# Transformer block: adapted attention, shared feed-forward expert and routed mixture of experts

A Trainium2 kernel in raw Bass, and a series of changes to it. Each change is traced through the code, then its result is given.

The kernel runs three stages in turn, each with one instruction program per engine and its own semaphores. `stage_attention` walks 8 blocks of 512 tokens, overlaps projections with the attention of the previous block, and stores `x1`, `xf` and the transposed `xfT` to DRAM. `stage_shared` splits each block of `xfT` into a high and a low part, runs 11 steps of the shared expert with three-term matmuls, adds the gated result to `x1`, and lets the pool queue scatter routed pairs into `table`. `stage_experts` gathers rows tile by tile through that table, runs one expert per tile and scatters the results with an accumulating DMA into `out`. Double buffers are picked by parity, and most hand-overs are waits on a count computed from the block, unit or tile index.

## The inputs

The reference program's inputs, by name, type and shape:

~~~text
x: float32 [64, 64, 512]
itok_B_0_6: int32 [64]
itok_B_1_198: int32 [64]
L0_cond_W: float32 [512, 512]
L0_cond_A: float32 [8, 16, 512]
L0_cond_Bm: float32 [8, 512, 16]
L0_cond_scalings: float32 [8]
L0_attn_Wq: float32 [512, 512]
L0_attn_Wk: float32 [512, 512]
L0_attn_Wv: float32 [512, 512]
L0_attn_Wo: float32 [512, 512]
L0_cond2_weights: float32 [200, 64, 64]
L0_ffn_gate_w: float32 [8, 512]
L0_ffn_expert_fc1: float32 [8, 352, 512]
L0_ffn_expert_fc2: float32 [8, 352, 512]
L0_ffn_expert_proj: float32 [8, 512, 352]
L0_ffn_shared_fc1: float32 [1408, 512]
L0_ffn_shared_fc2: float32 [1408, 512]
L0_ffn_shared_proj: float32 [512, 1408]
L0_ffn_shared_gate_w: float32 [1, 512]
~~~

## The kernel

This version passes the check below. Parts that the changes do not touch are left out, as marked.

~~~python
from contextlib import ExitStack
import concourse.bass as bass
from concourse import mybir
P = 128
F32 = mybir.dt.float32
F32R = mybir.dt.float32r
I32 = mybir.dt.int32
ALU = mybir.AluOpType
ACT = mybir.ActivationFunctionType
AX_X = mybir.AxisListType.X
B, T, D = 64, 64, 512
N = B * T
KD = D // P
H, DH = 16, 32
ADAPTERS, RANK = 8, 16
E, TOPK, FE = 8, 2, 352
FS = 1408
KS = FS // P
BLK = 512
NBLK = N // BLK
UNITS = BLK // P
NT = N // P
BB = BLK // T
SCALE = float(DH) ** -0.5
MASKED = -3.0e38
ROUTED = (TOPK * N + E * (P - 1)) // P
TILES = ROUTED + ROUTED % 2
FCH = [(0, 128), (128, 128), (256, 96)]
SWAP = [i ^ 1 for i in range(32)]
XA, HG, KG, QG, VG = 0, 1, 5, 9, 13
GROUPS = 17
# ... lines 32 to 34 left out
    def d(n=1):
        for _ in range(n):
            if groups:
                steps.append(("dense", groups.pop(0)))
# ... lines 39 to 75 left out
def stage_attention(nc, a, keep):
    with ExitStack() as ctx:
        def sb(name, shape, dt=F32):
            return ctx.enter_context(nc.sbuf_tensor(name, shape, dt))
        def sem(name):
            return ctx.enter_context(nc.semaphore(name))
# ... lines 82 to 90 left out
        KT = [sb(f"KT{i}", [P, KD, BLK]) for i in range(2)]
        QT = [sb(f"QT{i}", [P, KD, BLK]) for i in range(2)]
        V = sb("V", [P, UNITS, D])
# ... lines 94 to 96 left out
        PT = [sb(f"PT{i}", [P, 4, P]) for i in range(2)]
# ... lines 98 to 114 left out
        ps = [ctx.enter_context(nc.psum_tensor(f"ps{i}", [P, 512], F32)) for i in range(8)]
        SB, DB, OB, XB = ps[0:4], ps[4:6], ps[6], ps[7]
# ... lines 117 to 131 left out
        s_ohi, s_olo = sem("o_hi_done"), sem("o_lo_done")
        s_wo, s_x1 = sem("wo_done"), sem("x1_done")
        s_xt = [sem(f"x_tokens_loaded{i}") for i in range(2)]
        s_mw = [sem(f"mix_weights_loaded{i}") for i in range(2)]
        s_x1st = [sem(f"x1_stored{i}") for i in range(2)]
        s_mix, s_xfe, s_mixT, s_xfTe = sem("mix_done"), sem("xf_copied"), sem("mixT_done"), sem("xfT_copied")
        s_turn = sem("buffer_turn")
        s_rt, s_rte = sem("router_done"), sem("logits_copied")
        s_xfst, s_xfTst = sem("xf_stored"), sem("xfT_stored")
        WLOADS = [("A", a["A_T"].rearrange("(k p) m -> p k m", p=P), A_hi, A_lo),
                  ("W", a["W_T"].rearrange("(k p) m -> p k m", p=P), w_hi["W"], w_lo["W"]),
                  ("B", a["B_T"], B_hi, B_lo)]
        WLOADS += [(n, a[f"{n}_T"].rearrange("(k p) m -> p k m", p=P), w_hi[n], w_lo[n])
                   for n in ("Wk", "Wq", "Wv", "Wo")]
        WREADY = {n: i + 1 for i, (n, *_) in enumerate(WLOADS)}
        stage_bufs = [KT[1], QT[1], V]
        def staged(i, dst):
            flat = stage_bufs[i % 3][:].rearrange("p a b -> p (a b)")
            n = dst[:].free_size()
            return flat[:, 0:n]
        def flat(t):
            return t[:] if len(t.shape) == 2 else t[:].rearrange("p a b -> p (a b)")
        def blk(ii, p, per, c=0):
            return ii * (2 * per) + (per * p + c)
        def unit(jj, q, u, per=1, c=0):
            return jj * (2 * UNITS * per) + (per * (UNITS * q + u) + c)
        def bank_of(p, k):
            return (GROUPS * p + k) % 2
        def bank_uses(ii, p, k):
            return ii * GROUPS + (GROUPS * p + k) // 2
        def positive(eng, s, value):
            if isinstance(value, int) and value <= 0:
                return
            eng.wait_ge(s, value)
        CONSTS = 9
        def unit_half(jj, q, u, per):
            return jj * (UNITS * per) + per * ((UNITS * q + u) // 2)
        def load_x(sp, ii, p):
            for c in range(KD):
                first = isinstance(ii, int) and ii == 0 and p == 0 and c < 2
                if not first:
                    sp.wait_ge(s_xlo, blk(ii, p, KD, c - 1))
                sp.dma_start(raw[c % 2][:], a["x_T"][c * P:(c + 1) * P, bass.ds(blk(ii, p, BLK), BLK)])\
                  .then_inc(s_raw[c % 2], 16)
        def run(eng, handlers):
            def step(dense, attn):
                for kind, arg in schedule(dense is not None, attn is not None):
                    f = handlers.get(kind)
                    if f is None:
                        continue
                    if kind == "dense":
                        f(*dense, arg)
                    else:
                        f(*attn, arg)
            def xload(ii, p):
                if "xload" in handlers:
                    handlers["xload"](ii, p)
            xload(0, 0)
            step((0, 0), None)
            xload(0, 1)
            step((0, 1), (0, 0))
            with eng.Fori(1, NBLK // 2) as ii:
                xload(ii, 0)
                step((ii, 0), (ii - 1, 1))
                xload(ii, 1)
                step((ii, 1), (ii, 0))
            step(None, (NBLK // 2 - 1, 1))
        with nc.Block() as block:
            @block.sync
            def _(sp):
# ... lines 202 to 222 left out
                def xload(ii, p):
                    if isinstance(ii, int) and ii == 0 and p == 0:
                        return
                    load_x(sp, ii, p)
                def load(jj, q, u):
                    j = u % 2
                    if not (isinstance(jj, int) and jj == 0 and q == 0 and u < 2):
                        sp.wait_ge(s_mix, unit(jj, q, u, 1, -1))
                        sp.sem_inc(s_turn, 1)
                        sp.wait_ge(s_x1st[j], unit_half(jj, q, u, 16))
                    g = unit(jj, q, u)
                    sp.dma_start(x1[j][:], a["x"][bass.ds(g * P, P), :]).then_inc(s_xt[j], 16)
                    for m in range(2):
                        c = sp.value_load(cond[0:1, bass.ds(g * 2 + m, 1)], min_val=0, max_val=a["mix_w"].shape[0] - 1)
                        sp.dma_start(mixw[j][m * T:(m + 1) * T, m * T:(m + 1) * T],
                                     a["mix_w"][bass.ds(c, 1), :, :].rearrange("o c d -> (o c) d")).then_inc(s_mw[j], 16)
                def wo(jj, q, u):
                    g = unit(jj, q, u)
                    sp.wait_ge(s_x1, unit(jj, q, u, 1, 1))
                    sp.dma_start(a["x1"][bass.ds(g * P, P), :], x1[u % 2][:]).then_inc(s_x1st[u % 2], 16)
                def mix(jj, q, u):
                    g = unit(jj, q, u)
                    sp.wait_ge(s_xfe, unit(jj, q, u, 1, 1))
                    sp.dma_start(a["xf"][bass.ds(g * P, P), :], xf[:]).then_inc(s_xfst, 16)
                def mixT(jj, q, u):
                    g = unit(jj, q, u)
                    sp.wait_ge(s_xfTe, unit(jj, q, u, 1, 1))
                    sp.dma_start(a["xfT"][bass.ds(g, 1), :, :].rearrange("g p n -> (g p) n"),
                                 xfT[:].rearrange("p k n -> p (k n)")).then_inc(s_xfTst, 16)
                run(sp, {"xload": xload, "load": load, "wo": wo, "mix": mix, "mixT": mixT})
                for s in s_x1st:
                    sp.wait_ge(s, 16 * (NT // 2))
                sp.wait_ge(s_xfst, 16 * NT)
                sp.wait_ge(s_xfTst, 16 * NT)
            @block.scalar
            def _(act):
                def split_x(ii, p):
                    for c in range(KD):
                        act.wait_ge(s_raw[c % 2], blk(ii, p, 32, 16 * (c // 2 + 1)))
                        if c == 0:
                            positive(act, s_dense, blk(ii, p, GROUPS, HG + KD - GROUPS))
                        act.activation(x_hi[:, c, :], raw[c % 2][:], ACT.Copy).then_inc(s_xhi, 1)
                for i, (n, _, hi, _) in enumerate(WLOADS):
                    act.wait_ge(s_wraw[i % 3], 16 * (i // 3 + 1))
                    act.activation(flat(hi), staged(i, hi), ACT.Copy).then_inc(s_whi, 1)
                    if i == 1:
                        split_x(0, 0)
                def xload(ii, p):
                    if isinstance(ii, int) and ii == 0 and p == 0:
                        return
                    split_x(ii, p)
                def dense(ii, p, k):
                    bank = DB[bank_of(p, k)]
                    if k == XA:
                        act.wait_ge(s_free[bank_of(p, k)], bank_uses(ii, p, k) + 1)
                        act.activation(xa_hi[:], xa_f[:], ACT.Copy).then_inc(s_xahi, 1)
                        return
                    act.wait_ge(s_dense, blk(ii, p, GROUPS, k + 1))
                    if k < KG:
                        act.activation(h_hi[:, k - HG, :], bank[:], ACT.Copy).then_inc(s_hhi, 1)
                    elif k < VG:
                        n = k - KG
                        positive(act, s_swp, blk(ii, p, 8, n - 1))
                        act.activation(rot[n % 2][:], bank[:], ACT.Copy).then_inc(s_free[bank_of(p, k)], 1)
                    else:
                        act.activation(V[:, k - VG, :], bank[:], ACT.Copy).then_inc(s_free[bank_of(p, k)], 1)
                def soft(jj, q, ur):
                    u, r = ur
# ... lines 291 to 296 left out
                def PTc(jj, q, ur):
                    u, r = ur
                    act.wait_ge(s_pt, unit(jj, q, u, 4, r + 1))
                    positive(act, s_pv, unit(jj, q, u, 4, r - 1))
                    act.activation(PT[r % 2][:].rearrange("p c k -> p (c k)"), SB[r][:], ACT.Copy).then_inc(s_pte, 1)
                def oT(jj, q, u):
                    act.wait_ge(s_pv, unit(jj, q, u, 4, 4))
                    positive(act, s_wo, unit(jj, q, u))
                    act.activation(o_hi[:].rearrange("p c k -> p (c k)"), OB[:], ACT.Copy).then_inc(s_ohi, 1)
                def mix(jj, q, u):
                    act.wait_ge(s_mix, unit(jj, q, u, 1, 1))
                    positive(act, s_mixT, unit(jj, q, u))
                    positive(act, s_xfst, unit(jj, q, u, 16))
                    act.activation(xf[:], XB[:], ACT.Copy).then_inc(s_xfe, 1)
                def mixT(jj, q, u):
                    act.wait_ge(s_mixT, unit(jj, q, u, 1, 1))
                    positive(act, s_rt, unit(jj, q, u))
                    positive(act, s_xfTst, unit(jj, q, u, 16))
                    act.activation(xfT[:].rearrange("p c k -> p (c k)"), XB[:], ACT.Copy).then_inc(s_xfTe, 1)
                run(act, {"xload": xload, "dense": dense, "soft": soft, "PT": PTc, "oT": oT, "mix": mix, "mixT": mixT})
            @block.gpsimd
            def _(pool):
                nc.gpsimd.memset(zero[:], 0.0).then_inc(s_zero, 1)
                for m in mixw:
                    nc.gpsimd.memset(m[:], 0.0).then_inc(s_zero, 1)
                def dense(ii, p, k):
# ... lines 323 to 326 left out
                    sw = swp[n % 2][:]
                    pool.wait_ge(s_swp, blk(ii, p, 8, n + 1))
                    if k == KG and isinstance(ii, int) and ii == 0 and p == 0:
                        pool.wait_ge(s_const, CONSTS * 16)
                    nc.gpsimd.tensor_tensor(sw.rearrange("p (b t) -> p b t", t=T), sw.rearrange("p (b t) -> p b t", t=T),
                                            sin[:].unsqueeze(1).broadcast_to([P, BB, T]), ALU.mult).then_inc(s_sind, 1)
                    pool.wait_ge(s_sind, blk(ii, p, 8, n + 1))
                    pool.wait_ge(s_cosd, blk(ii, p, 8, n + 1))
                    nc.gpsimd.tensor_tensor(dst, dst, sw, ALU.add).then_inc(s_rope, 1)
                run(pool, {"dense": dense})
            @block.tensor
            def _(pe):
                def three(out, pairs, more=False, before=False):
                    n = len(pairs)
                    for i, ((lh, ll), (rh, rl)) in enumerate(pairs):
                        pe.matmul(out, lh, rh, start=(i == 0 and not before), stop=False)
                        pe.matmul(out, lh, rl, start=False, stop=False)
                        last = pe.matmul(out, ll, rh, start=False, stop=(i == n - 1 and not more))
                    return last
                def need(n, ii, p, upto=0):
                    if isinstance(ii, int) and ii == 0 and p == upto:
                        pe.wait_ge(s_wlo, WREADY[n])
                def dense(ii, p, k):
# ... lines 350 to 352 left out
                    if k == XA:
                        need("A", ii, p)
                        pe.wait_ge(s_xlo, blk(ii, p, KD, KD))
                        last = three(out, [((A_hi[:, c, :], A_lo[:, c, :]), (x_hi[:, c, :], x_lo[:, c, :]))
                                           for c in range(KD)])
# ... lines 358 to 417 left out
                def last_v(pe, jj, q):
                    for k in (GROUPS - 2, GROUPS - 1):
                        pe.wait_ge(s_free[bank_of(q, k)], bank_uses(jj, q, k) + 1)
# ... lines 421 to 434 left out
                def mixT(jj, q, u):
                    pe.wait_ge(s_xfe, unit(jj, q, u, 1, 1))
                    for c in range(KD):
                        mm = pe.transpose(XB[:, c * P:(c + 1) * P], xf[:, c * P:(c + 1) * P], ident[:])
                    mm.then_inc(s_mixT, 1)
                def router(jj, q, u):
                    pe.wait_ge(s_xfTe, unit(jj, q, u, 1, 1))
                    for c in range(KD):
                        mm = pe.matmul(XB[:, 0:E + 1], xfT[:, c, :], gate[:, c, :], start=(c == 0), stop=(c == KD - 1))
                    mm.then_inc(s_rt, 1)
                run(pe, {"dense": dense, "scores": scores, "PT": PTp, "PV": PV, "wo": wo, "mix": mix,
                         "mixT": mixT, "router": router})
            @block.vector
            def _(dve):
                v = nc.vector
                def split_x(ii, p):
                    for c in range(KD):
                        dve.wait_ge(s_xhi, blk(ii, p, KD, c + 1))
                        v.tensor_tensor(x_lo[:, c, :], raw[c % 2][:], x_hi[:, c, :].bitcast(F32), ALU.subtract)\
                         .then_inc(s_xlo, 1)
                for i, (n, _, hi, lo) in enumerate(WLOADS):
                    dve.wait_ge(s_whi, i + 1)
                    v.tensor_tensor(flat(lo), staged(i, hi), flat(hi).bitcast(F32), ALU.subtract).then_inc(s_wlo, 1)
                    if i == 0:
                        dve.wait_ge(s_const, CONSTS * 16)
# ... lines 460 to 466 left out
                def xload(ii, p):
                    if isinstance(ii, int) and ii == 0 and p == 0:
                        return
                    split_x(ii, p)
                def dense(ii, p, k):
                    b = bank_of(p, k)
                    if k == XA:
# ... lines 474 to 479 left out
                        dve.wait_ge(s_xahi, blk(ii, p, 1, 1))
                        v.tensor_tensor(xa_lo[:], xa_f[:], xa_hi[:].bitcast(F32), ALU.subtract).then_inc(s_xalo, 1)
                    elif k < KG:
                        dve.wait_ge(s_hhi, blk(ii, p, KD, k - HG + 1))
# ... lines 484 to 514 left out
                def oT(jj, q, u):
                    dve.wait_ge(s_ohi, unit(jj, q, u, 1, 1))
                    v.tensor_tensor(o_lo[:].rearrange("p c k -> p (c k)"), OB[:],
                                    o_hi[:].rearrange("p c k -> p (c k)").bitcast(F32), ALU.subtract).then_inc(s_olo, 1)
                def wo(jj, q, u):
                    dve.wait_ge(s_wo, unit(jj, q, u, 1, 1))
                    dve.wait_ge(s_xt[u % 2], unit_half(jj, q, u, 16) + 16)
                    v.tensor_tensor(x1[u % 2][:], XB[:], x1[u % 2][:], ALU.add).then_inc(s_x1, 1)
                def router(jj, q, u):
                    dve.wait_ge(s_rt, unit(jj, q, u, 1, 1))
                    v.tensor_copy(keep["logits"][:, bass.ds(unit(jj, q, u), 1), :],
                                  XB[:, 0:E + 1].unsqueeze(1)).then_inc(s_rte, 1)
                run(dve, {"xload": xload, "dense": dense, "soft": soft, "norm": norm, "oT": oT, "wo": wo, "router": router})
def stage_shared(nc, a, keep):
    with ExitStack() as ctx:
        def sb(name, shape, dt=F32):
            return ctx.enter_context(nc.sbuf_tensor(name, shape, dt))
        def sem(name):
            return ctx.enter_context(nc.semaphore(name))
        PIECE = FS
# ... lines 535 to 559 left out
        ps = [ctx.enter_context(nc.psum_tensor(f"pt{i}", [P, 512], F32)) for i in range(8)]
# ... lines 561 to 564 left out
        s_xraw = [sem(f"s2_x_raw{i}") for i in range(2)]
        s_xhi, s_xlo = sem("s2_x_hi"), sem("s2_x_lo")
        s_step = sem("s2_routing_step")
        s_exp, s_counts, s_pairs = sem("s2_router_exp"), sem("s2_counts"), sem("s2_pairs")
        s_tinit, s_tcopy = sem("s2_table_init"), sem("s2_pair_copied")
        s_tst = [sem(f"s2_pair_stored{i}") for i in range(2)]
        s_tb, s_issue = sem("s2_routed"), sem("s2_pair_issued")
        s_fc, s_silu, s_h, s_hhi, s_hlo = sem("s2_fc"), sem("s2_silu"), sem("s2_h"), sem("s2_h_hi"), sem("s2_h_lo")
        s_pj, s_yt, s_yo, s_g = sem("s2_proj"), sem("s2_y"), sem("s2_y_read"), sem("s2_gate_column")
        s_x1 = [sem(f"s2_x1_loaded{i}") for i in range(2)]
        s_ost = [sem(f"s2_out_stored{i}") for i in range(2)]
        f1_v = a["sfc1_T"].rearrange("(k p) m -> p k m", p=P)
        f2_v = a["sfc2_T"].rearrange("(k p) m -> p k m", p=P)
# ... lines 578 to 585 left out
        NP_ = len(pieces)
        FC_PIECES = 2 * KD
        PREFIX_READ = 17
        def blk(ii, p, per, c=0):
            return ii * (2 * per) + (per * p + c)
        def positive(eng, s, value):
            if isinstance(value, int) and value <= 0:
                return
            eng.wait_ge(s, value)
        def blocks(eng, body):
            body(0, 0)
            body(0, 1)
            with eng.Fori(1, NBLK // 2) as ii:
                body(ii, 0)
                body(ii, 1)
        with nc.Block() as block:
            @block.sync
            def _(sp):
                consts = ((ones, a["ones"]), (before, a["before"]), (starts, a["starts"]), (tno, a["tno"]), (tok, a["tok"]))
                for dst, src in consts:
                    sp.dma_start(dst[:], src).then_inc(s_const, 16)
                sp.dma_start(lower[:].rearrange("p a b -> p (a b)"), a["lower"]).then_inc(s_const, 16)
                sp.dma_start(a["table"], a["table_init"]).then_inc(s_tinit, 16)
                def load_x(ii, p):
                    for c in range(UNITS):
                        positive(sp, s_xlo, blk(ii, p, UNITS, c - 1))
                        if isinstance(ii, int) and ii == 0 and p == 0 and c == 0:
                            sp.wait_ge(s_plo, NP_)
                        sp.dma_start(raw[c % 2][:, 0:D], a["xfT"][bass.ds(blk(ii, p, UNITS, c), 1), :, :]
                                     .rearrange("g p n -> (g p) n"))\
                          .then_inc(s_xraw[c % 2], 16)
                for i, (src, _, _, n) in enumerate(pieces):
                    if i >= 2:
                        sp.wait_ge(s_plo, i - 1)
                    dst = raw[i % 2][:, 0:n]
                    if len(src.shape) == 3:
# ... lines 622 to 624 left out
                def body(ii, p):
                    if not (isinstance(ii, int) and False):
                        nii, np_ = (ii, 1) if p == 0 else (ii + 1, 0)
                        if not (p == 1 and last_pair[0]):
                            load_x(nii, np_)
                    for t in range(UNITS):
                        j = t % 2
                        n = blk(ii, p, 2, t // 2)
                        positive(sp, s_ost[j], n * 16)
                        row = blk(ii, p, BLK, t * P)
                        sp.dma_start(x1[j][:], a["x1"][bass.ds(row, P), :]).then_inc(s_x1[j], 16)
                        if t >= 1:
                            store(ii, p, t - 1)
                    store(ii, p, UNITS - 1)
                def store(ii, p, t):
                    sp.wait_ge(s_yo, blk(ii, p, UNITS, t + 1))
                    sp.dma_start(a["out"][bass.ds(blk(ii, p, BLK, t * P), P), :], x1[t % 2][:]).then_inc(s_ost[t % 2], 16)
                last_pair = [False]
                body(0, 0)
# ... lines 644 to 653 left out
            def _(act):
                def split_x(ii, p):
                    for c in range(KD):
                        act.wait_ge(s_xraw[c % 2], blk(ii, p, 32, 16 * (c // 2 + 1)))
                        if c == 0:
                            positive(act, s_fc, blk(ii, p, KS, -KS))
                        act.activation(x_hi[p][:, :, c * P:(c + 1) * P], raw[c % 2][:, 0:D].rearrange("p (k n) -> p k n", k=KD),
                                       ACT.Copy).then_inc(s_xhi, 1)
                lg = keep["logits"]
                for i, (_, hi, _, n) in enumerate(pieces):
                    act.wait_ge(s_praw[i % 2], 16 * (i // 2 + 1))
                    act.activation(hi, raw[i % 2][:, 0:n], ACT.Copy).then_inc(s_phi, 1)
                    if i == 0:
                        act.activation(sg[:], lg[:, :, E], ACT.Exp, scale=-1.0).then_inc(s_exp, 1)
# ... lines 668 to 670 left out
                def body(ii, p, more=True):
                    for m in range(KS):
                        n = blk(ii, p, KS, m)
                        j = (KS * p + m) % 2
                        act.wait_ge(s_fc, n + 1)
                        positive(act, s_h, n - 1)
                        act.activation(silu[j], F1[j][:], ACT.Silu).then_inc(s_silu, 1)
                        act.wait_ge(s_h, n + 1)
                        positive(act, s_pj, n - 1)
                        act.activation(h_hi[j][:], hf[j], ACT.Copy).then_inc(s_hhi, 1)
                        if m == 3 and more:
                            split_x(*((ii, 1) if p == 0 else (ii + 1, 0)))
# ... lines 683 to 690 left out
            def _(pool):
                pool.wait_ge(s_pairs, 1)
                pool.wait_ge(s_tinit, 16)
                rows = rowi[:].rearrange("p k j -> p (k j)")
                pays = pair[:].rearrange("p k j w -> p (k j) w")
                def put(ii, j, first):
                    n = ii * 2 + j
                    if not first:
                        pool.wait_ge(s_tst[j], ii * 16)
                    nc.gpsimd.tensor_copy(tix[j][:], rows[:, bass.ds(n, 1)]).then_inc(s_tcopy, 1)
                    nc.gpsimd.tensor_copy(tpay[j][:].unsqueeze(1), pays[:, bass.ds(n, 1), :]).then_inc(s_tcopy, 1)
                    pool.wait_ge(s_tcopy, n * 2 + 2)
                    pool.sem_inc(s_issue, 1)
                    nc.gpsimd.indirect_dma_start(out=a["table"], out_offset=bass.IndirectOffsetOnAxis(ap=tix[j][:], axis=0),
                                                 in_=tpay[j][:], in_offset=None).then_inc(s_tst[j], 16)
                put(0, 0, True)
                put(0, 1, True)
                with pool.Fori(1, NT) as ii:
                    put(ii, 0, False)
                    put(ii, 1, False)
                for s in s_tst:
                    pool.wait_ge(s, 16 * NT)
            @block.tensor
            def _(pe):
                pe.wait_ge(s_const, 96)
                pe.wait_ge(s_tb, 1)
                m = both[:].rearrange("p j e -> p (j e)")
                pe.matmul(F1[0][:, 0:NT * E], before[:], m, start=True, stop=True).then_inc(s_counts, 1)
                pe.matmul(F1[1][:, 0:NT * E], ones[:], m, start=True, stop=True).then_inc(s_counts, 1)
                def three(out, lh, ll, rh, rl, first, last):
                    pe.matmul(out, lh, rh, start=first, stop=False)
                    pe.matmul(out, lh, rl, start=False, stop=False)
                    return pe.matmul(out, ll, rh, start=False, stop=last)
                def proj(ii, p, m):
# ... lines 725 to 728 left out
                    pe.wait_ge(s_hlo, n + 1)
                    for t in range(UNITS):
                        if m == 0:
                            positive(pe, s_yo, blk(ii, p, UNITS, t + 1 - UNITS))
                        c = slice(t * P, (t + 1) * P)
                        mm = three(Y[t][:], h_hi[j][:, c], h_lo[j][:, c], pj_hi[:, m, :], pj_lo[:, m, :], m == 0, m == KS - 1)
                        if t == UNITS - 1:
                            mm.then_inc(s_pj, 1)
                        elif m == KS - 1:
                            mm.then_inc(s_yt, 1)
                def body(ii, p):
                    for m in range(KS):
                        n = blk(ii, p, KS, m)
                        j = (KS * p + m) % 2
                        if m == 0:
                            pe.wait_ge(s_xlo, blk(ii, p, KD, KD))
                            if isinstance(ii, int) and ii == 0 and p == 0:
                                pe.wait_ge(s_plo, FC_PIECES)
                                pe.wait_ge(s_step, PREFIX_READ)
                        positive(pe, s_h, n - 1)
                        c = slice(m * P, (m + 1) * P)
                        for bank, hi, lo in ((F1[j], f1_hi, f1_lo), (F2[j], f2_hi, f2_lo)):
                            for k in range(KD):
                                mm = three(bank[:], hi[:, k, c], lo[:, k, c], x_hi[p][:, k, :], x_lo[p][:, k, :],
                                           k == 0, k == KD - 1)
                        mm.then_inc(s_fc, 1)
                        if m:
                            proj(ii, p, m - 1)
                    proj(ii, p, KS - 1)
                blocks(pe, body)
            @block.vector
            def _(dve):
                v = nc.vector
                steps = [0]
                def then(ins):
                    ins.then_inc(s_step, 1)
                    steps[0] += 1
                    dve.wait_ge(s_step, steps[0])
# ... lines 767 to 778 left out
                def rank():
# ... lines 780 to 787 left out
                    for k in range(TOPK):
                        then(v.tensor_scalar(pick[:, k, :, :], cnt[:], float(k), None, ALU.is_equal))
                    v.tensor_tensor(both[:], pick[:, 0, :, :], pick[:, 1, :, :], ALU.add).then_inc(s_tb, 1)
                    dve.wait_ge(s_tb, 1)
                def places():
                    dve.wait_ge(s_counts, 2)
# ... lines 794 to 822 left out
                    then(v.tensor_scalar(rowb[:], rowi[:], P.bit_length() - 1, None, ALU.logical_shift_right))
                    then(v.tensor_scalar(rowa[:], rowa[:], TILES, None, ALU.mult))
                    v.tensor_tensor(rowi[:], rowa[:], rowb[:], ALU.add).then_inc(s_pairs, 1)
                def split_x(ii, p):
                    for c in range(KD):
                        dve.wait_ge(s_xhi, blk(ii, p, KD, c + 1))
                        t = slice(c * P, (c + 1) * P)
                        v.tensor_tensor(x_lo[p][:, :, t], raw[c % 2][:, 0:D].rearrange("p (k n) -> p k n", k=KD),
                                        x_hi[p][:, :, t].bitcast(F32), ALU.subtract)\
                         .then_inc(s_xlo, 1)
                parts = [softmax, rank, places, pairs]
                for i, (_, hi, lo, n) in enumerate(pieces):
                    dve.wait_ge(s_phi, i + 1)
                    v.tensor_tensor(lo, raw[i % 2][:, 0:n], hi.bitcast(F32), ALU.subtract).then_inc(s_plo, 1)
                    if i == 0:
                        dve.wait_ge(s_const, 96)
                    if i % 2 == 0 and i // 2 < len(parts):
                        parts[i // 2]()
                split_x(0, 0)
                def body(ii, p, more=True):
                    positive(dve, s_yo, blk(ii, p, UNITS))
                    v.tensor_copy(gcol[:], keep["gate"][:, bass.ds(blk(ii, p, UNITS), UNITS)]).then_inc(s_g, 1)
                    for m in range(KS):
                        n = blk(ii, p, KS, m)
                        j = (KS * p + m) % 2
                        dve.wait_ge(s_silu, n + 1)
                        positive(dve, s_hhi, n - 1)
                        v.tensor_tensor(hf[j], silu[j], F2[j][:], ALU.mult).then_inc(s_h, 1)
                        dve.wait_ge(s_hhi, n + 1)
                        v.tensor_tensor(h_lo[j][:], hf[j], h_hi[j][:].bitcast(F32), ALU.subtract).then_inc(s_hlo, 1)
                        if m == 3 and more:
                            split_x(*((ii, 1) if p == 0 else (ii + 1, 0)))
                    dve.wait_ge(s_g, blk(ii, p, 1, 1))
                    for t in range(UNITS):
                        if t < UNITS - 1:
                            dve.wait_ge(s_yt, blk(ii, p, UNITS - 1, t + 1))
                        else:
                            dve.wait_ge(s_pj, blk(ii, p, KS, KS))
                        dve.wait_ge(s_x1[t % 2], blk(ii, p, 32, 16 * (t // 2 + 1)))
                        v.scalar_tensor_tensor(x1[t % 2][:], Y[t][:], gcol[:, t:t + 1], x1[t % 2][:], ALU.mult, ALU.add)\
                         .then_inc(s_yo, 1)
                body(0, 0)
                body(0, 1)
                with dve.Fori(1, NBLK // 2 - 1) as ii:
# ... lines 867 to 870 left out
def stage_experts(nc, a, keep):
    with ExitStack() as ctx:
        def sb(name, shape, dt=F32):
            return ctx.enter_context(nc.sbuf_tensor(name, shape, dt))
        def sem(name):
            return ctx.enter_context(nc.semaphore(name))
# ... lines 877 to 887 left out
        h = [sb(f"e_h{i}", [P, FE]) for i in two]
        hT = [sb(f"e_hT{i}", [P, len(FCH), P]) for i in two]
        y = [sb(f"e_y{i}", [P, D]) for i in two]
        ps = [ctx.enter_context(nc.psum_tensor(f"pu{i}", [P, 512], F32)) for i in range(8)]
        TX, TH, H1, H2, Y = ps[0], ps[1], ps[2:4], ps[4:6], ps[6:8]
        s_tab, s_id, s_w = sem("table_loaded"), sem("e_ident_loaded"), sem("expert_weights")
        s_issue = sem("row_move_issued")
        s_gix, s_six, s_wt = sem("gather_index"), sem("scatter_index"), sem("weight_column")
        s_g = [sem(f"gathered{i}") for i in two]
        s_tx, s_txe, s_f1, s_f2 = sem("xT_done"), sem("xT_copied"), sem("fc1_done"), sem("fc2_done")
        s_silu, s_h, s_th, s_the = sem("e_silu_done"), sem("e_h_done"), sem("hT_done"), sem("hT_copied")
        s_pj, s_yo, s_add = sem("e_proj_done"), sem("y_copied"), sem("y_added")
        def at(ii, p, per=1, c=0):
            return ii * (2 * per) + (per * p + c)
        def positive(eng, s, value):
            if isinstance(value, int) and value <= 0:
                return
            eng.wait_ge(s, value)
        def tiles(eng, body):
            for ii in (0, 1):
                body(ii, 0)
                body(ii, 1)
            with eng.Fori(2, TILES // 2 - 1) as ii:
                body(ii, 0)
                body(ii, 1)
            body(TILES // 2 - 1, 0)
            body(TILES // 2 - 1, 1)
        def after(ii, p, n):
            ii, p = ii + (p + n) // 2, (p + n) % 2
            return None if isinstance(ii, int) and ii >= TILES // 2 else (ii, p)
        with nc.Block() as block:
            @block.sync
            def _(sp):
                sp.dma_start(table[:].rearrange("p t w -> p (t w)"), a["table"].rearrange("(p t) w -> p (t w)", p=P))\
                  .then_inc(s_tab, 16)
                sp.dma_start(ident[:], a["ident"]).then_inc(s_id, 16)
                for e in range(E):
# ... lines 925 to 934 left out
            def _(pool):
                pool.wait_ge(s_tab, 16)
                toks = table[:].rearrange("p t w -> p (t w)")
                def gather(ii, p):
                    positive(pool, s_tx, at(ii, p, 1, -1))
                    positive(pool, s_g[p], ii * 16)
                    nc.gpsimd.tensor_copy(gix[p][:], toks[:, bass.ds(at(ii, p, 2), 1)]).then_inc(s_gix, 1)
                    pool.wait_ge(s_gix, at(ii, p, 1, 1))
                    pool.sem_inc(s_issue, 1)
                    nc.gpsimd.indirect_dma_start(out=xg[p][:], out_offset=None, in_=a["xf"],
                                                 in_offset=bass.IndirectOffsetOnAxis(ap=gix[p][:], axis=0))\
                      .then_inc(s_g[p], 16)
                def body(ii, p):
                    if (nxt := after(ii, p, 2)) is not None:
                        gather(*nxt)
                    positive(pool, s_add, at(ii, p, 16))
                    nc.gpsimd.tensor_copy(six[p][:], toks[:, bass.ds(at(ii, p, 2), 1)]).then_inc(s_six, 1)
                    pool.wait_ge(s_six, at(ii, p, 1, 1))
                    pool.wait_ge(s_yo, at(ii, p, 1, 1))
                    pool.sem_inc(s_issue, 1)
                    nc.gpsimd.indirect_dma_start(out=a["out"], out_offset=bass.IndirectOffsetOnAxis(ap=six[p][:], axis=0),
                                                 in_=y[p][:], in_offset=None, compute_op=ALU.add).then_inc(s_add, 16)
                gather(0, 0)
                gather(0, 1)
                tiles(pool, body)
                pool.wait_ge(s_add, 16 * TILES)
            @block.scalar
            def _(act):
                def copy_x(ii, p):
                    act.wait_ge(s_tx, at(ii, p, 1, 1))
                    positive(act, s_f2, at(ii, p, 1, -1))
                    act.activation(xgT[p][:].rearrange("p c t -> p (c t)"), TX[:], ACT.Copy).then_inc(s_txe, 1)
                def gate(ii, p):
                    act.wait_ge(s_f1, at(ii, p, 1, 1))
                    positive(act, s_h, at(ii, p, 1, -1))
                    act.activation(silu[p][:], H1[p][:, 0:FE], ACT.Silu).then_inc(s_silu, 1)
                def body(ii, p):
                    if (nxt := after(ii, p, 1)) is not None:
                        gate(*nxt)
                    if (nxt := after(ii, p, 2)) is not None:
                        copy_x(*nxt)
# ... lines 976 to 980 left out
            def _(pe):
                def turn_x(ii, p):
                    pe.wait_ge(s_g[p], ii * 16 + 16)
                    positive(pe, s_txe, at(ii, p))
                    for c in range(KD):
                        mm = pe.transpose(TX[:, c * P:(c + 1) * P], xg[p][:, c * P:(c + 1) * P], ident[:])
                    mm.then_inc(s_tx, 1)
                def expert(ii, p):
                    return pe.value_load(keep["expert"][0:1, bass.ds(at(ii, p), 1)], min_val=0, max_val=E - 1)
                def fc(ii, p, e, w, bank, done):
                    positive(pe, s_h, at(ii, p, 1, -1))
                    for c in range(KD):
                        mm = pe.matmul(bank[:, 0:FE], xgT[p][:, c, :], w[:, c, bass.ds(e * FE, FE)],
                                       start=(c == 0), stop=(c == KD - 1))
                    mm.then_inc(done, 1)
                def turn_h(ii, p):
                    pe.wait_ge(s_h, at(ii, p, 1, 1))
                    positive(pe, s_the, at(ii, p))
                    for c, (f, w) in enumerate(FCH):
                        mm = pe.transpose(TH[0:w, c * P:(c + 1) * P], h[p][:, f:f + w], ident[:])
                    mm.then_inc(s_th, 1)
                def proj(ii, p, e):
                    pe.wait_ge(s_the, at(ii, p, 1, 1))
                    positive(pe, s_yo, at(ii, p, 1, -1))
                    for c, (_, w) in enumerate(FCH):
                        mm = pe.matmul(Y[p][:], hT[p][0:w, c, :],
                                       pj[0:w, bass.ds(e * len(FCH) + c, 1), :].rearrange("p o n -> p (o n)"),
                                       start=(c == 0), stop=(c == len(FCH) - 1))
                    mm.then_inc(s_pj, 1)
                def body(ii, p):
                    nxt = after(ii, p, 1)
                    if nxt is not None:
                        e1 = expert(*nxt)
                        pe.wait_ge(s_w, e1 * 64 + 64)
                        pe.wait_ge(s_txe, at(*nxt, 1, 1))
                        fc(*nxt, e1, f1, H1[nxt[1]], s_f1)
                    turn_h(ii, p)
                    if nxt is not None:
                        fc(*nxt, e1, f2, H2[nxt[1]], s_f2)
                    proj(ii, p, expert(ii, p))
                    if (nxt := after(ii, p, 2)) is not None:
                        turn_x(*nxt)
# ... lines 1023 to 1032 left out
            def _(dve):
                v = nc.vector
                flat = table[:].rearrange("p t w -> p (t w)")
                dve.wait_ge(s_tab, 16)
                def weigh(ii, p):
                    v.tensor_copy(wt[p][:], flat[:, bass.ds(at(ii, p, 2, 1), 1)]).then_inc(s_wt, 1)
                    dve.wait_ge(s_wt, at(ii, p, 1, 1))
                    dve.wait_ge(s_silu, at(ii, p, 1, 1))
# ... lines 1041 to 1044 left out
                def body(ii, p):
                    dve.wait_ge(s_th, at(ii, p, 1, 1))
                    positive(dve, s_pj, at(ii, p, 1, -1))
                    full = sum(w == P for _, w in FCH)
                    w = FCH[-1][1]
                    v.tensor_copy(hT[p][:, 0:full, :].rearrange("p c t -> p (c t)"), TH[:, 0:full * P])
                    v.tensor_copy(hT[p][0:w, full, :], TH[0:w, full * P:(full + 1) * P]).then_inc(s_the, 1)
                    if (nxt := after(ii, p, 1)) is not None:
                        weigh(*nxt)
                    dve.wait_ge(s_pj, at(ii, p, 1, 1))
                    positive(dve, s_add, at(ii, p, 16, -16))
                    v.tensor_copy(y[p][:], Y[p][:]).then_inc(s_yo, 1)
                weigh(0, 0)
                tiles(dve, body)
def build(nc, a):
    a["xf"] = nc.dram_tensor("xf_rows", [N + P, D], F32).ap()
    a["xfT"] = nc.dram_tensor("xf_T", [NT, P, D], F32).ap()
    a["x1"] = nc.dram_tensor("x1_rows", [N, D], F32).ap()
    a["table"] = nc.dram_tensor("slot_table", [P * TILES, 2], F32).ap()
    with ExitStack() as ctx:
        keep = {"logits": ctx.enter_context(nc.sbuf_tensor("logits", [P, NT, E + 1], F32)),
                "gate": ctx.enter_context(nc.sbuf_tensor("gate_keep", [P, NT], F32)),
                "expert": ctx.enter_context(nc.sbuf_tensor("tile_expert", [1, TILES], I32))}
        stage_attention(nc, a, keep)
        stage_shared(nc, a, keep)
        stage_experts(nc, a, keep)
# ... lines 1071 to 1114 left out
def kernel(**inputs):
# ... lines 1116 to 1120 left out
    a = {n: nc.dram_tensor(f"in_{n}", v.shape, mybir.dt.from_np(v.dtype), kind="ExternalInput").ap() for n, v in arrays.items()}
    a["out"] = nc.dram_tensor("out", [N + P, D], F32, kind="ExternalOutput").ap()
# ... lines 1123 to 1126 left out
~~~

## The check

Each version is built for the chip and then run in the instruction-level simulator with its race detector on. The run must end, and the outputs must be finite and agree with the reference within bounds. A version can fail by a data race (a PSUM bank conflict among them), a semaphore race, a deadlock, NaN or inf, wrong values, a read of memory that it has not written, or a refusal by the build. The simulator fills memory that was never written with NaN and refuses most reads of bytes that still belong to an earlier tile.

## Change 1, to the kernel above

This one passes the check and is taken as given; a later change starts from it.

~~~diff
--- before.py
+++ after.py
@@ -228,7 +228,6 @@
                     j = u % 2
                     if not (isinstance(jj, int) and jj == 0 and q == 0 and u < 2):
                         sp.wait_ge(s_mix, unit(jj, q, u, 1, -1))
-                        sp.sem_inc(s_turn, 1)
                         sp.wait_ge(s_x1st[j], unit_half(jj, q, u, 16))
                     g = unit(jj, q, u)
                     sp.dma_start(x1[j][:], a["x"][bass.ds(g * P, P), :]).then_inc(s_xt[j], 16)
~~~

## Change 2, to the kernel above

~~~diff
--- before.py
+++ after.py
@@ -657,8 +657,7 @@
                         act.wait_ge(s_xraw[c % 2], blk(ii, p, 32, 16 * (c // 2 + 1)))
                         if c == 0:
                             positive(act, s_fc, blk(ii, p, KS, -KS))
-                        act.activation(x_hi[p][:, :, c * P:(c + 1) * P], raw[c % 2][:, 0:D].rearrange("p (k n) -> p k n", k=KD),
-                                       ACT.Copy).then_inc(s_xhi, 1)
+                        act.activation(x_hi[p][:, c, :], raw[c % 2][:, 0:BLK], ACT.Copy).then_inc(s_xhi, 1)
                 lg = keep["logits"]
                 for i, (_, hi, _, n) in enumerate(pieces):
                     act.wait_ge(s_praw[i % 2], 16 * (i // 2 + 1))
~~~

The change makes the scalar engine's `split_x` in `stage_shared` write each loaded `raw` buffer to `x_hi[p][:, c, :]` instead of to a column slice across all chunks. Two things are to be checked: whether the layout `load_x` puts in `raw[c % 2]` is that of `x_hi[p][:, c, :]`, and whether the slice the vector engine's `split_x` subtracts is written when `s_xhi` releases it.

`load_x` fetches entry `blk(ii, p, UNITS, c)` of `a["xfT"]`, which `mixT` stored from `xfT[:].rearrange("p k n -> p (k n)")`. So `raw[c % 2]` holds all four feature chunks of one 128-token unit. The matmul takes `x_hi[p][:, k, :]` as feature chunk k of 512 tokens. The copy puts units where chunks belong, which spoils the products.

An unwritten read comes before that. In block 0 the vector engine's `split_x` is released at `s_xhi` 1, counted when the scalar engine has filled chunk 0 of `x_hi[0]`. With `t` covering columns 0 to 127 it reads `x_hi[p][:, :, t]`, which spans chunks 0 to 3.

Chunk 2 is copied from `load_x`'s second load into `raw[0]`, and `load_x` holds that load at c = 2 until `s_xlo` reaches 1, the increment of this very subtraction. Chunk 3 follows chunk 2 on the scalar queue. The subtraction therefore reads two chunks that nothing has written as `x_hi[0]`, while the matmuls still wait for `s_xlo` at 4.

Verdict: it reads memory that it has not written, or goes out of bounds.

Result: the version read memory that it had not written, or went out of bounds.

~~~text
RuntimeError: Attempt to read data for sbuf tensor xb_hi0 (id: 74) accessed memory that's potentially conflicting with
  - QT0 (line 79, 
~~~

## Change 3, on top of change 1

~~~diff
--- before.py
+++ after.py
@@ -246,8 +246,8 @@
                 def mixT(jj, q, u):
                     g = unit(jj, q, u)
                     sp.wait_ge(s_xfTe, unit(jj, q, u, 1, 1))
-                    sp.dma_start(a["xfT"][bass.ds(g, 1), :, :].rearrange("g p n -> (g p) n"),
-                                 xfT[:].rearrange("p k n -> p (k n)")).then_inc(s_xfTst, 16)
+                    sp.dma_start(a["xfT"].rearrange("(k p) n -> p k n", p=P)[:, :, bass.ds(g * P, P)],
+                                 xfT[:]).then_inc(s_xfTst, 16)
                 run(sp, {"xload": xload, "load": load, "wo": wo, "mix": mix, "mixT": mixT})
                 for s in s_x1st:
                     sp.wait_ge(s, 16 * (NT // 2))
@@ -567,7 +567,7 @@
         s_exp, s_counts, s_pairs = sem("s2_router_exp"), sem("s2_counts"), sem("s2_pairs")
         s_tinit, s_tcopy = sem("s2_table_init"), sem("s2_pair_copied")
         s_tst = [sem(f"s2_pair_stored{i}") for i in range(2)]
-        s_tb, s_issue = sem("s2_routed"), sem("s2_pair_issued")
+        s_tb = sem("s2_routed")
         s_fc, s_silu, s_h, s_hhi, s_hlo = sem("s2_fc"), sem("s2_silu"), sem("s2_h"), sem("s2_h_hi"), sem("s2_h_lo")
         s_pj, s_yt, s_yo, s_g = sem("s2_proj"), sem("s2_y"), sem("s2_y_read"), sem("s2_gate_column")
         s_x1 = [sem(f"s2_x1_loaded{i}") for i in range(2)]
@@ -606,12 +606,11 @@
                 sp.dma_start(lower[:].rearrange("p a b -> p (a b)"), a["lower"]).then_inc(s_const, 16)
                 sp.dma_start(a["table"], a["table_init"]).then_inc(s_tinit, 16)
                 def load_x(ii, p):
-                    for c in range(UNITS):
-                        positive(sp, s_xlo, blk(ii, p, UNITS, c - 1))
+                    for c in range(KD):
+                        positive(sp, s_xlo, blk(ii, p, KD, c - 1))
                         if isinstance(ii, int) and ii == 0 and p == 0 and c == 0:
                             sp.wait_ge(s_plo, NP_)
-                        sp.dma_start(raw[c % 2][:, 0:D], a["xfT"][bass.ds(blk(ii, p, UNITS, c), 1), :, :]
-                                     .rearrange("g p n -> (g p) n"))\
+                        sp.dma_start(raw[c % 2][:, 0:BLK], a["xfT"][c * P:(c + 1) * P, bass.ds(blk(ii, p, BLK), BLK)])\
                           .then_inc(s_xraw[c % 2], 16)
                 for i, (src, _, _, n) in enumerate(pieces):
                     if i >= 2:
@@ -656,8 +655,7 @@
                         act.wait_ge(s_xraw[c % 2], blk(ii, p, 32, 16 * (c // 2 + 1)))
                         if c == 0:
                             positive(act, s_fc, blk(ii, p, KS, -KS))
-                        act.activation(x_hi[p][:, :, c * P:(c + 1) * P], raw[c % 2][:, 0:D].rearrange("p (k n) -> p k n", k=KD),
-                                       ACT.Copy).then_inc(s_xhi, 1)
+                        act.activation(x_hi[p][:, c, :], raw[c % 2][:, 0:BLK], ACT.Copy).then_inc(s_xhi, 1)
                 lg = keep["logits"]
                 for i, (_, hi, _, n) in enumerate(pieces):
                     act.wait_ge(s_praw[i % 2], 16 * (i // 2 + 1))
@@ -699,7 +697,7 @@
                     nc.gpsimd.tensor_copy(tix[j][:], rows[:, bass.ds(n, 1)]).then_inc(s_tcopy, 1)
                     nc.gpsimd.tensor_copy(tpay[j][:].unsqueeze(1), pays[:, bass.ds(n, 1), :]).then_inc(s_tcopy, 1)
                     pool.wait_ge(s_tcopy, n * 2 + 2)
-                    pool.sem_inc(s_issue, 1)
+                    pool.wait_ge(s_tinit, 16)
                     nc.gpsimd.indirect_dma_start(out=a["table"], out_offset=bass.IndirectOffsetOnAxis(ap=tix[j][:], axis=0),
                                                  in_=tpay[j][:], in_offset=None).then_inc(s_tst[j], 16)
                 put(0, 0, True)
@@ -825,9 +823,7 @@
                 def split_x(ii, p):
                     for c in range(KD):
                         dve.wait_ge(s_xhi, blk(ii, p, KD, c + 1))
-                        t = slice(c * P, (c + 1) * P)
-                        v.tensor_tensor(x_lo[p][:, :, t], raw[c % 2][:, 0:D].rearrange("p (k n) -> p k n", k=KD),
-                                        x_hi[p][:, :, t].bitcast(F32), ALU.subtract)\
+                        v.tensor_tensor(x_lo[p][:, c, :], raw[c % 2][:, 0:BLK], x_hi[p][:, c, :].bitcast(F32), ALU.subtract)\
                          .then_inc(s_xlo, 1)
                 parts = [softmax, rank, places, pairs]
                 for i, (_, hi, lo, n) in enumerate(pieces):
@@ -890,7 +886,6 @@
         ps = [ctx.enter_context(nc.psum_tensor(f"pu{i}", [P, 512], F32)) for i in range(8)]
         TX, TH, H1, H2, Y = ps[0], ps[1], ps[2:4], ps[4:6], ps[6:8]
         s_tab, s_id, s_w = sem("table_loaded"), sem("e_ident_loaded"), sem("expert_weights")
-        s_issue = sem("row_move_issued")
         s_gix, s_six, s_wt = sem("gather_index"), sem("scatter_index"), sem("weight_column")
         s_g = [sem(f"gathered{i}") for i in two]
         s_tx, s_txe, s_f1, s_f2 = sem("xT_done"), sem("xT_copied"), sem("fc1_done"), sem("fc2_done")
@@ -939,7 +934,7 @@
                     positive(pool, s_g[p], ii * 16)
                     nc.gpsimd.tensor_copy(gix[p][:], toks[:, bass.ds(at(ii, p, 2), 1)]).then_inc(s_gix, 1)
                     pool.wait_ge(s_gix, at(ii, p, 1, 1))
-                    pool.sem_inc(s_issue, 1)
+                    pool.wait_ge(s_tab, 16)
                     nc.gpsimd.indirect_dma_start(out=xg[p][:], out_offset=None, in_=a["xf"],
                                                  in_offset=bass.IndirectOffsetOnAxis(ap=gix[p][:], axis=0))\
                       .then_inc(s_g[p], 16)
@@ -950,7 +945,7 @@
                     nc.gpsimd.tensor_copy(six[p][:], toks[:, bass.ds(at(ii, p, 2), 1)]).then_inc(s_six, 1)
                     pool.wait_ge(s_six, at(ii, p, 1, 1))
                     pool.wait_ge(s_yo, at(ii, p, 1, 1))
-                    pool.sem_inc(s_issue, 1)
+                    pool.wait_ge(s_tab, 16)
                     nc.gpsimd.indirect_dma_start(out=a["out"], out_offset=bass.IndirectOffsetOnAxis(ap=six[p][:], axis=0),
                                                  in_=y[p][:], in_offset=None, compute_op=ALU.add).then_inc(s_add, 16)
                 gather(0, 0)
@@ -1057,7 +1052,7 @@
                 tiles(dve, body)
 def build(nc, a):
     a["xf"] = nc.dram_tensor("xf_rows", [N + P, D], F32).ap()
-    a["xfT"] = nc.dram_tensor("xf_T", [NT, P, D], F32).ap()
+    a["xfT"] = nc.dram_tensor("xf_T", [D, N], F32).ap()
     a["x1"] = nc.dram_tensor("x1_rows", [N, D], F32).ap()
     a["table"] = nc.dram_tensor("slot_table", [P * TILES, 2], F32).ap()
     with ExitStack() as ctx:
~~~

The change stores `xfT` as one `[D, N]` matrix, adapts its store, loads and splits, and replaces the `s_issue` increments by repeated waits. Two things are to be checked: whether the elements `mixT` stores are those `load_x` and `split_x` expect for each chunk and token, and whether each indirect DMA starts only after its index and data buffers are written.

`mixT` now writes element (p, k, n) of unit g to row k * 128 + p and column g * 128 + n. `load_x` takes rows `c * P:(c + 1) * P` and 512 columns from `blk(ii, p, BLK)`, so `raw[c % 2]` holds feature chunk c of the block's four units. Both `split_x` functions place it at `[:, c, :]`, and the matmul pairs `hi[:, k, c]` with `x_hi[p][:, k, :]`. `KD` and `UNITS` are both 4, so the counts keep their values. `sp.wait_ge(s_xfTst, 16 * NT)`, 512 for 32 stores, ends the first stage's sync program. Stored and loaded elements agree.

In `put` the copies into `tix[j]` and `tpay[j]` add 1 each to `s_tcopy`, and the wait at `n * 2 + 2` covers both. For tile T the gather waits for `s_gix` at T + 1, the scatter for `s_six` and `s_yo` at T + 1. The added waits at 16 repeat a wait at the head of their pool programs and are already met. Each DMA starts behind its buffers' writes.

Verdict: it passes the check.

Result: the version passed the check.

## Change 4, on top of change 3

~~~diff
--- before.py
+++ after.py
@@ -135,7 +135,6 @@
         s_mw = [sem(f"mix_weights_loaded{i}") for i in range(2)]
         s_x1st = [sem(f"x1_stored{i}") for i in range(2)]
         s_mix, s_xfe, s_mixT, s_xfTe = sem("mix_done"), sem("xf_copied"), sem("mixT_done"), sem("xfT_copied")
-        s_turn = sem("buffer_turn")
         s_rt, s_rte = sem("router_done"), sem("logits_copied")
         s_xfst, s_xfTst = sem("xf_stored"), sem("xfT_stored")
         WLOADS = [("A", a["A_T"].rearrange("(k p) m -> p k m", p=P), A_hi, A_lo),
@@ -835,7 +834,6 @@
                         parts[i // 2]()
                 split_x(0, 0)
                 def body(ii, p, more=True):
-                    positive(dve, s_yo, blk(ii, p, UNITS))
                     v.tensor_copy(gcol[:], keep["gate"][:, bass.ds(blk(ii, p, UNITS), UNITS)]).then_inc(s_g, 1)
                     for m in range(KS):
                         n = blk(ii, p, KS, m)
~~~

The change deletes the allocation of `s_turn` and the vector engine's wait on `s_yo` before it refills `gcol` for a block. Two things are to be checked: whether the refill of `gcol` stays ordered after the previous block's `scalar_tensor_tensor` reads without that wait, and whether no remaining instruction names `s_turn`.

`gcol` is one buffer: each block's `tensor_copy` writes all four columns, and `scalar_tensor_tensor` reads `gcol[:, t:t + 1]` for t = 0 to 3. Before t = 3 of block 0 the vector engine waits for `s_pj`, a matmul count, and for `s_x1[1]` at 32. The sync queue issued that load after `s_ost[1]` at 16, the store of t = 1, which had waited for `s_yo` at 2. Reads 0 and 1 are thereby known to be over. Reads 2 and 3 raise `s_yo` to 3 and 4, and the next vector instruction is block 1's `tensor_copy` into `gcol`, with no wait in front.

The shared queue does not close the gap. The Trainium skill's page on VectorE perf modes calls the DRAIN a start-to-start gap and no data fence, and lets an instruction that is not held start earlier. The refill races with the read of `gcol[:, 2:3]`.

As for `s_turn`, the version it starts from prints only the allocation, which issues nothing. The unordered write to `gcol` decides.

Verdict: it fails with a data race.

Result: the version failed with a data race.

~~~text
RaceCondition: Single-core race (core 0)
WRITE(gcol) without proper synchronization with prior op READ(gcol) which is DVE instruction #1053, but this WRITE is only synchronized with DVE instructions through #1052.
Prior Instruction I-8981 : DVE TensorScalarPtr wait:S[s2_x1_loaded0]>=32 out=[dt.float32@x1s0_set:[[512, 128], [1, 512]]] in=[dt.float32@pt6_set:[[512, 128], [1, 512]], dt.float32@gcol_set+2:[[4, 128], [1, 1]], dt.float32@x1s0_set:[[512, 128], [1, 512]]] op0=AluOpType.mult reverse0=False op1=AluOpType.add reverse1=False apply_transpose=False is_tensor_scalar_addr=False is_scalar_tensor_tensor=True is_tensor_tensor_scan=False negate_second_output=False  update:S[s2_y_read]++1
[cut]
~~~

## Change 5, on top of change 3

~~~diff
--- before.py
+++ after.py
@@ -135,7 +135,6 @@
         s_mw = [sem(f"mix_weights_loaded{i}") for i in range(2)]
         s_x1st = [sem(f"x1_stored{i}") for i in range(2)]
         s_mix, s_xfe, s_mixT, s_xfTe = sem("mix_done"), sem("xf_copied"), sem("mixT_done"), sem("xfT_copied")
-        s_turn = sem("buffer_turn")
         s_rt, s_rte = sem("router_done"), sem("logits_copied")
         s_xfst, s_xfTst = sem("xf_stored"), sem("xfT_stored")
         WLOADS = [("A", a["A_T"].rearrange("(k p) m -> p k m", p=P), A_hi, A_lo),
@@ -697,7 +696,6 @@
                     nc.gpsimd.tensor_copy(tix[j][:], rows[:, bass.ds(n, 1)]).then_inc(s_tcopy, 1)
                     nc.gpsimd.tensor_copy(tpay[j][:].unsqueeze(1), pays[:, bass.ds(n, 1), :]).then_inc(s_tcopy, 1)
                     pool.wait_ge(s_tcopy, n * 2 + 2)
-                    pool.wait_ge(s_tinit, 16)
                     nc.gpsimd.indirect_dma_start(out=a["table"], out_offset=bass.IndirectOffsetOnAxis(ap=tix[j][:], axis=0),
                                                  in_=tpay[j][:], in_offset=None).then_inc(s_tst[j], 16)
                 put(0, 0, True)
@@ -729,10 +727,10 @@
                             positive(pe, s_yo, blk(ii, p, UNITS, t + 1 - UNITS))
                         c = slice(t * P, (t + 1) * P)
                         mm = three(Y[t][:], h_hi[j][:, c], h_lo[j][:, c], pj_hi[:, m, :], pj_lo[:, m, :], m == 0, m == KS - 1)
-                        if t == UNITS - 1:
+                        if m == KS - 1:
+                            mm.then_inc(s_yt, 1)
+                        elif t == UNITS - 1:
                             mm.then_inc(s_pj, 1)
-                        elif m == KS - 1:
-                            mm.then_inc(s_yt, 1)
                 def body(ii, p):
                     for m in range(KS):
                         n = blk(ii, p, KS, m)
@@ -835,7 +833,6 @@
                         parts[i // 2]()
                 split_x(0, 0)
                 def body(ii, p, more=True):
-                    positive(dve, s_yo, blk(ii, p, UNITS))
                     v.tensor_copy(gcol[:], keep["gate"][:, bass.ds(blk(ii, p, UNITS), UNITS)]).then_inc(s_g, 1)
                     for m in range(KS):
                         n = blk(ii, p, KS, m)
@@ -849,10 +846,7 @@
                             split_x(*((ii, 1) if p == 0 else (ii + 1, 0)))
                     dve.wait_ge(s_g, blk(ii, p, 1, 1))
                     for t in range(UNITS):
-                        if t < UNITS - 1:
-                            dve.wait_ge(s_yt, blk(ii, p, UNITS - 1, t + 1))
-                        else:
-                            dve.wait_ge(s_pj, blk(ii, p, KS, KS))
+                        dve.wait_ge(s_yt, blk(ii, p, UNITS, t + 1))
                         dve.wait_ge(s_x1[t % 2], blk(ii, p, 32, 16 * (t // 2 + 1)))
                         v.scalar_tensor_tensor(x1[t % 2][:], Y[t][:], gcol[:, t:t + 1], x1[t % 2][:], ALU.mult, ALU.add)\
                          .then_inc(s_yo, 1)
@@ -934,7 +928,6 @@
                     positive(pool, s_g[p], ii * 16)
                     nc.gpsimd.tensor_copy(gix[p][:], toks[:, bass.ds(at(ii, p, 2), 1)]).then_inc(s_gix, 1)
                     pool.wait_ge(s_gix, at(ii, p, 1, 1))
-                    pool.wait_ge(s_tab, 16)
                     nc.gpsimd.indirect_dma_start(out=xg[p][:], out_offset=None, in_=a["xf"],
                                                  in_offset=bass.IndirectOffsetOnAxis(ap=gix[p][:], axis=0))\
                       .then_inc(s_g[p], 16)
@@ -945,7 +938,6 @@
                     nc.gpsimd.tensor_copy(six[p][:], toks[:, bass.ds(at(ii, p, 2), 1)]).then_inc(s_six, 1)
                     pool.wait_ge(s_six, at(ii, p, 1, 1))
                     pool.wait_ge(s_yo, at(ii, p, 1, 1))
-                    pool.wait_ge(s_tab, 16)
                     nc.gpsimd.indirect_dma_start(out=a["out"], out_offset=bass.IndirectOffsetOnAxis(ap=six[p][:], axis=0),
                                                  in_=y[p][:], in_offset=None, compute_op=ALU.add).then_inc(s_add, 16)
                 gather(0, 0)
~~~

The change removes `s_turn`, the repeated waits before indirect DMAs and the `s_yo` wait before `gcol` is refilled, and signals the last unit's last-step projection, like the other units', on `s_yt` instead of `s_pj`. Two things are to be checked: whether the refill of `gcol` stays ordered after the previous block's reads, and whether `s_pj` reaches every count that the scalar engine's `body` waits for.

Block 0's `scalar_tensor_tensor` reads `gcol[:, t:t + 1]` for t = 0 to 3, and block 1's `body` opens with the `tensor_copy` that rewrites all four columns. Before t = 3 the vector engine waits for `s_yt` at 4, a projection count, and for `s_x1[1]` at 32. That load followed `s_ost[1]` at 16, the store of t = 1, which waited for `s_yo` at 2. So reads 0 and 1 are known to be over. Reads 2 and 3, `s_yo` 3 and 4, are covered by no wait, and issue order on one queue is not completion. The refill races with the read of `gcol[:, 2:3]`.

`s_pj` now gets 10 counts per block, from m = 0 to 9. At block 2, m = 0, n is 22 and the scalar engine needs 21, while two blocks give 20. The next count is step 22's own projection, behind `s_hlo` at 23, which needs the `h_hi` copy that is waiting. That circle is a second fault, but it closes in the third block; the refill comes at the start of the second.

Verdict: it fails with a data race.

Result: the version failed with a data race.

~~~text
RaceCondition: Single-core race (core 0)
WRITE(gcol) without proper synchronization with prior op READ(gcol) which is DVE instruction #1053, but this WRITE is only synchronized with DVE instructions through #1052.
Prior Instruction I-8977 : DVE TensorScalarPtr wait:S[s2_x1_loaded0]>=32 out=[dt.float32@x1s0_set:[[512, 128], [1, 512]]] in=[dt.float32@pt6_set:[[512, 128], [1, 512]], dt.float32@gcol_set+2:[[4, 128], [1, 1]], dt.float32@x1s0_set:[[512, 128], [1, 512]]] op0=AluOpType.mult reverse0=False op1=AluOpType.add reverse1=False apply_transpose=False is_tensor_scalar_addr=False is_scalar_tensor_tensor=True is_tensor_tensor_scan=False negate_second_output=False  update:S[s2_y_read]++1
[cut]
~~~

## Change 6, to the kernel above

~~~diff
--- before.py
+++ after.py
@@ -700,7 +700,6 @@
                     nc.gpsimd.tensor_copy(tix[j][:], rows[:, bass.ds(n, 1)]).then_inc(s_tcopy, 1)
                     nc.gpsimd.tensor_copy(tpay[j][:].unsqueeze(1), pays[:, bass.ds(n, 1), :]).then_inc(s_tcopy, 1)
                     pool.wait_ge(s_tcopy, n * 2 + 2)
-                    pool.sem_inc(s_issue, 1)
                     nc.gpsimd.indirect_dma_start(out=a["table"], out_offset=bass.IndirectOffsetOnAxis(ap=tix[j][:], axis=0),
                                                  in_=tpay[j][:], in_offset=None).then_inc(s_tst[j], 16)
                 put(0, 0, True)
@@ -732,10 +731,10 @@
                             positive(pe, s_yo, blk(ii, p, UNITS, t + 1 - UNITS))
                         c = slice(t * P, (t + 1) * P)
                         mm = three(Y[t][:], h_hi[j][:, c], h_lo[j][:, c], pj_hi[:, m, :], pj_lo[:, m, :], m == 0, m == KS - 1)
-                        if t == UNITS - 1:
+                        if m == KS - 1:
+                            mm.then_inc(s_yt, 1)
+                        elif t == UNITS - 1:
                             mm.then_inc(s_pj, 1)
-                        elif m == KS - 1:
-                            mm.then_inc(s_yt, 1)
                 def body(ii, p):
                     for m in range(KS):
                         n = blk(ii, p, KS, m)
~~~

The change deletes the `s_issue` increment in `put` and makes every last-step projection increment `s_yt`, leaving `s_pj` for the earlier steps. Two things are to be checked: whether the indirect DMA reads `tix[j]` and `tpay[j]` only after both copies have landed, and whether `s_pj` and `s_yt` reach, at the right projections, the counts that the scalar and vector engines wait for.

In `put` the copies into `tix[j]` and `tpay[j]` add 1 each to `s_tcopy`, and `pool.wait_ge(s_tcopy, n * 2 + 2)` still stands before the indirect DMA. The deleted increment held nothing back, so both buffers are written when the DMA starts.

`proj` runs for m = 0 to 10. At m = 10 all four units now raise `s_yt`, so block 0 yields `s_yt` 4 and `s_pj` 10. The scalar engine's waits in block 0 need `s_pj` 9 and are met. The vector engine's waits for t = 0 to 2 need `s_yt` 1, 2 and 3 and are met. For t = 3 it executes `dve.wait_ge(s_pj, blk(ii, p, KS, KS))`, which needs 11.

The eleventh count is block 1's `proj` at m = 0, behind `pe.wait_ge(s_hlo, n + 1)` with n = 11, so 12. Block 0 gave `s_hlo` 11. The twelfth is the subtraction into `h_lo[1]` in the vector engine's next `body`, behind its wait for t = 3. The vector engine waits for the tensor engine and the tensor engine for the vector engine; neither moves.

Verdict: it deadlocks.

Result: the version deadlocked.

~~~text
DeadlockException: Deadlock detected!
simulate(): machine quiescent with 5 timeline(s) still parked — deadlock:
  Core 0: DVE waits for PE, PE waits for DVE.
  The program has branches, so an instruction said to be still to come may never run.
  Core 0: DVE is stuck at I-9013 (EventSemaphore, just before kernel.py:861): s2_proj (Sem177) is 10 and must be >= 11. PE I-7521 (Matmult, kernel.py:722) would add 1, but comes 12 instructions after I-7506, where PE is stuck; 29 more instructions would add to it.
  Core 0: PE is stuck at I-7506 (EventSemaphore, just before kernel.py:720): s2_h_lo (Sem176) is 11 and must be >= 12. DVE I-9021 (TensorTensor, kernel.py:851) would add 1, but comes 5 instructions after I-9013, where DVE is stuck; 54 more instructions would add to it.
[cut]
~~~
